# A change to a kernel

A Trainium2 kernel in Tile. Each change is traced through the code before it is run; then its result is given, and at the end why.

## The inputs

From the reference program:

~~~python
kernel_name = 'mk_adj_resnorm_d2_adj_512_6993a5'
def setup_inputs(seed: int = 0):
    np.random.seed(seed)
    _w = jnp.asarray
    def _rec_inputs():
        import jax
        import jax.numpy as jnp
        _gk = jax.random.key(seed)
        x = -0.000929 + 1 * jax.random.normal(jax.random.fold_in(_gk, 1), (64, 256, 512), jnp.float32)
        _a = jax.random.bernoulli(jax.random.fold_in(_gk, 2), 0.125, (256, 256))
        _a = jnp.logical_or(_a, jnp.swapaxes(_a, -1, -2))
        _a = jnp.logical_or(_a, jnp.eye(256, dtype=bool))
        adj = _a.astype(jnp.int32)
        return x, adj
    x, adj = _rec_inputs()
    def _L0_gnn_setup():
        import jax, jax.numpy as jnp
        import numpy as np
        B, K, DIN, DOUT = (32, 64, 512, 512)
        key = jax.random.key(seed)
        k1, k2, k3, k4 = jax.random.split(key, 4)
        x = jax.random.normal(k1, (B, K, DIN), dtype=jnp.float32)
        adj = jax.random.randint(k2, (K, K), 0, 2, dtype=jnp.int32)
        W = jax.random.normal(k3, (DOUT, 2 * DIN), dtype=jnp.float32) * 0.02
        b = jax.random.normal(k4, (DOUT,), dtype=jnp.float32) * 0.02
        return {'x': x, 'adj': adj, 'W': W, 'b': b}
    _L0_gnn_all = _L0_gnn_setup()
    _L0_gnn_in = {k: v for k, v in _L0_gnn_all.items() if k in ('W', 'b', )}
    del _L0_gnn_all
    def _L1_gnn_setup():
        import jax, jax.numpy as jnp
        import numpy as np
        D_MODEL = 512
        NUM_HEADS = 8
        D_HEAD = D_MODEL // NUM_HEADS
        B, N = (4, 2048)
        key = jax.random.key(seed)
        ks = jax.random.split(key, 10)
        s = 1.0 / np.sqrt(D_MODEL)
        inp = {'h': jax.random.normal(ks[0], (B, N, D_MODEL), dtype=jnp.float32), 'adj': jax.random.randint(ks[1], (N, N), 0, 2, dtype=jnp.int32), 'Wq': jax.random.uniform(ks[2], (D_MODEL, D_MODEL), jnp.float32, -s, s), 'bq': jax.random.uniform(ks[3], (D_MODEL,), jnp.float32, -s, s), 'Wk': jax.random.uniform(ks[4], (D_MODEL, D_MODEL), jnp.float32, -s, s), 'bk': jax.random.uniform(ks[5], (D_MODEL,), jnp.float32, -s, s), 'Wv': jax.random.uniform(ks[6], (D_MODEL, D_MODEL), jnp.float32, -s, s), 'bv': jax.random.uniform(ks[7], (D_MODEL,), jnp.float32, -s, s), 'Wo': jax.random.uniform(ks[8], (D_MODEL, D_MODEL), jnp.float32, -s, s), 'bo': jax.random.uniform(ks[9], (D_MODEL,), jnp.float32, -s, s)}
        return inp
    _L1_gnn_all = _L1_gnn_setup()
    _L1_gnn_in = {k: v for k, v in _L1_gnn_all.items() if k in ('Wq', 'bq', 'Wk', 'bk', 'Wv', 'bv', 'Wo', 'bo', )}
    del _L1_gnn_all
    return {
        "x": x,
        "adj": adj,
        "L0_gnn_W": _L0_gnn_in["W"],
        "L0_gnn_b": _L0_gnn_in["b"],
        "L1_gnn_Wq": _L1_gnn_in["Wq"],
        "L1_gnn_bq": _L1_gnn_in["bq"],
        "L1_gnn_Wk": _L1_gnn_in["Wk"],
        "L1_gnn_bk": _L1_gnn_in["bk"],
        "L1_gnn_Wv": _L1_gnn_in["Wv"],
        "L1_gnn_bv": _L1_gnn_in["bv"],
        "L1_gnn_Wo": _L1_gnn_in["Wo"],
        "L1_gnn_bo": _L1_gnn_in["bo"],
    }
~~~

## The kernel

This version passes the check below. Parts that the changes do not touch are left out, as marked.

~~~python
from contextlib import ExitStack
import concourse.bass as bass
import concourse.tile as tile
from concourse import mybir
from concourse.masks import make_identity
from concourse._compat import with_exitstack
F32 = mybir.dt.float32
F32R = mybir.dt.float32r
I32 = mybir.dt.int32
AF = mybir.ActivationFunctionType
ALU = mybir.AluOpType
AX = mybir.AxisListType
PSUM = bass.MemoryType.PSUM
P = 128
EPS = 1e-5
MASK = -3e38
LIMIT = 1e25
def load_weights(nc, pool, w, name):
    t = pool.tile([P, w.shape[0] // P, w.shape[1]], F32, tag=name, name=name)
    nc.scalar.dma_start(out=t, in_=w.rearrange("(c p) o -> p c o", p=P))
    return t
def transposed_graph(nc, a, aT, ident, pool, tag="tr"):
    NT = a.shape[1]
    for jc in range(NT):
        pt = pool.tile([P, 512], F32, tag=tag, name="pt_a")
        for it in range(NT):
            nc.tensor.transpose(pt[:, it * P:(it + 1) * P], a[:, it, jc * P:(jc + 1) * P], ident)
        nc.vector.tensor_copy(aT[:, jc, :], pt[:, :NT * P])
def layernorm(nc, small, mhalf, t):
    st = small.tile([P, 6], F32, tag="st", name="st")
    nc.vector.bn_stats(st, t)
    mv = small.tile([P, 2], F32, tag="mv", name="mv")
    nc.vector.bn_aggr(mv, st)
    ve = small.tile([P, 1], F32, tag="ve", name="ve")
    nc.vector.tensor_scalar(ve, mv[:, 1:2], EPS, None, ALU.add)
    rstd = small.tile([P, 1], F32, tag="rstd", name="rstd")
    nc.gpsimd.tensor_tensor(rstd, ve, mhalf, ALU.pow)
    nc.vector.tensor_scalar(t, t, mv[:, 0:1], rstd, ALU.subtract, ALU.mult)
def general_path(tc, x, adj, wiT, wjT, b0, wqT, bq, wkT, bk, wvT, bv, woT, bo, out):
    nc = tc.nc
    B, N, D = x.shape
    NT, NC, DH = N // P, D // P, 64
    with ExitStack() as ctx:
        const = ctx.enter_context(tc.tile_pool(name="g_const", bufs=1))
        work = ctx.enter_context(tc.tile_pool(name="g_work", bufs=1))
        small = ctx.enter_context(tc.tile_pool(name="g_small", bufs=2))
        psum = ctx.enter_context(tc.tile_pool(name="g_psum", bufs=2, space=PSUM))
        ident = const.tile([P, P], F32, name="g_ident")
        make_identity(nc, ident)
        mhalf = const.tile([P, 1], F32, name="g_mhalf")
# ... lines 51 to 55 left out
        for n, b in (("b0", b0), ("bv", bv), ("bo", bo)):
            bias[n] = const.tile([P, D], F32, name="g_" + n)
            nc.sync.dma_start(out=bias[n], in_=b.to_broadcast([P, D]))
        for n, b in (("bq", bq), ("bk", bk)):
            bias[n] = const.tile([P, NC], F32, name="g_" + n)
            nc.sync.dma_start(out=bias[n], in_=b)
        adj_i = const.tile([P, NT, N], I32, name="g_adj")
        nc.sync.dma_start(out=adj_i, in_=adj.rearrange("(t p) j -> p t j", p=P))
        a = const.tile([P, NT, N], F32, name="g_a")
        nc.vector.tensor_copy(a, adj_i)
        aT = const.tile([P, NT, N], F32, name="g_aT")
        transposed_graph(nc, a, aT, ident, psum)
        deg = const.tile([P, NT], F32, name="g_deg")
        nc.vector.tensor_reduce(deg, a, AX.X, ALU.add)
        maskb = const.tile([P, NT, N], F32, name="g_maskb")
        nc.vector.tensor_scalar(maskb, a, 0.0, MASK, ALU.is_equal, ALU.mult)
        with tc.For_i(0, B, 1) as i:
            xb = work.tile([P, NT, D], F32, tag="x", name="g_x")
            nc.sync.dma_start(out=xb, in_=x[bass.ds(i, 1)].rearrange("b (t p) d -> p (b t) d", p=P))
            xd = work.tile([P, NT, D], F32, tag="xd", name="g_xd")
            for t in range(NT):
                nc.vector.tensor_scalar(xd[:, t, :], xb[:, t, :], deg[:, t:t + 1], None, ALU.mult)
            def transposed(src, name):
                dst = work.tile([P, NC, N], F32, tag=name, name=name)
                for c in range(NC):
                    pt = psum.tile([P, 512], F32, tag="tr", name="g_pt")
                    for t in range(NT):
                        nc.tensor.transpose(pt[:, t * P:(t + 1) * P], src[:, t, c * P:(c + 1) * P], ident)
                    nc.scalar.copy(dst[:, c, :], pt[:, :N])
                return dst
            xdT = transposed(xd, "g_xdT")
            axT = work.tile([P, NC, N], F32, tag="axT", name="g_axT")
            for c in range(NC):
                pa = psum.tile([P, 512], F32, tag="mm", name="g_pa")
# ... lines 90 to 93 left out
            h = work.tile([P, NT, D], F32, tag="h", name="g_h")
            for t in range(NT):
                ts = slice(t * P, (t + 1) * P)
                po = psum.tile([P, 512], F32, tag="mm", name="g_po")
# ... lines 98 to 106 left out
            qT = work.tile([P, NC, N], F32, tag="qT", name="g_qT")
            kT = work.tile([P, NC, N], F32, tag="kT", name="g_kT")
            for dst, w, b in ((qT, wq_sb, bias["bq"]), (kT, wk_sb, bias["bk"])):
                for oc in range(NC):
                    pq = psum.tile([P, 512], F32, tag="mm", name="g_pq")
# ... lines 112 to 115 left out
            v = work.tile([P, NT, D], F32, tag="v", name="g_v")
            for t in range(NT):
                pv = psum.tile([P, 512], F32, tag="mm", name="g_pv")
# ... lines 119 to 122 left out
            aoT = work.tile([P, NC, N], F32, tag="aoT", name="g_aoT")
            for hd in range(2 * NC):
                pr, j = divmod(hd, 2)
                rows = slice(j * DH, (j + 1) * DH)
                ps = psum.tile([P, NT, N], F32, tag="sc", name="g_ps")
# ... lines 128 to 130 left out
                pe = work.tile([P, NT, N], F32, tag="pe", name="g_pe")
                nc.vector.scalar_tensor_tensor(pe, ps, 0.125, maskb, ALU.mult, ALU.add)
                nmax = small.tile([P, NT], F32, tag="nmax", name="g_nmax")
                nc.vector.tensor_reduce(nmax, pe, AX.X, ALU.max, negate=True)
                nc.vector.tensor_scalar(nmax, nmax, -MASK / 3, None, ALU.min)
                sums = small.tile([P, NT], F32, tag="sums", name="g_sums")
# ... lines 137 to 139 left out
                rs = small.tile([P, NT], F32, tag="rs", name="g_rs")
# ... lines 141 to 143 left out
                pT = work.tile([P, NT, N], F32, tag="pT", name="g_pT")
                for kc in range(NT):
                    pt = psum.tile([P, 512], F32, tag="tr", name="g_pt")
# ... lines 147 to 149 left out
                pav = psum.tile([P, 512], F32, tag="mm", name="g_pav")
# ... lines 151 to 154 left out
            for t in range(NT):
                po = psum.tile([P, 512], F32, tag="mm", name="g_po")
# ... lines 157 to 182 left out
):
    nc = tc.nc
    keep = ctx.enter_context(tc.tile_pool(name="keep", bufs=1))
    flag = keep.tile([P, 1], I32, name="flag")
# ... lines 187 to 191 left out
def unshifted_path(ctx, tc, flag, x, adj, wiT, wjT, b0, wqT, bq, wkT, bk, wvT, bv, woT, bo, out):
    nc = tc.nc
    B, N, D = x.shape
    NT = N // P
    NC = D // P
    DH = 64
    R = 32
    NB = 2
    NG = B // NB
    H = D // 2
    SLOTS = NB * NC // 2
    QSCALE = 0.125
    RING = 6
    UP, DOWN, LIFT = 1 + 2.0 ** -12, 1 - 2.0 ** -13, 2.0 ** 12
    assert NT == 2 and NC == 4
    const = ctx.enter_context(tc.tile_pool(name="const", bufs=1))
    p1 = ctx.enter_context(tc.tile_pool(name="p1", bufs=1))
    p2 = ctx.enter_context(tc.tile_pool(name="p2", bufs=2))
    p3 = ctx.enter_context(tc.tile_pool(name="p3", bufs=3))
    p5 = ctx.enter_context(tc.tile_pool(name="p5", bufs=5))
    stream = ctx.enter_context(tc.tile_pool(name="stream", bufs=RING))
    small = ctx.enter_context(tc.tile_pool(name="small", bufs=4))
    dram = ctx.enter_context(tc.tile_pool(name="dram", bufs=1, space=bass.MemoryType.DRAM))
    ps_s = ctx.enter_context(tc.tile_pool(name="ps_s", bufs=2, space=PSUM))
    ps_v = ctx.enter_context(tc.tile_pool(name="ps_v", bufs=1, space=PSUM))
    ps_m = ctx.enter_context(tc.tile_pool(name="ps_m", bufs=3, space=PSUM))
    def bank(name):
        return ps_m.tile([P, 512], F32, tag="mm", name=name)
    def score_banks(name):
        return ps_s.tile([P, 2, 512], F32, tag="sc", name=name)
    def score_bank(name):
        return score_banks(name)[:, 0, :]
    def value_bank(name):
        return ps_v.tile([P, 512], F32, tag="av", name=name)
    def in_order(ins):
        tc.keep_in_program_order(ins)
    def anywhere(ins):
        pass
    def matmul(*args, **kw):
        in_order(nc.tensor.matmul(*args, **kw))
    def transpose(*args):
        in_order(nc.tensor.transpose(*args))
    xh = {}
    def load_x(b):
        if b < B:
            xh[b] = p5.tile([P, NT, D], F32, tag="xh", name="xh")
            in_order(nc.sync.dma_start(out=xh[b], in_=x[b].rearrange("(t p) d -> p t d", p=P)))
    b_bc = p1.tile([P, D], F32, tag="spread", name="b_bc")
    xB, hB = {}, {}
    def load_xB(b):
        if b < B:
            xB[b] = p1.tile([P, N // R, P], F32, tag="xB", name="xB")
            for q in range(D // P):
                in_order(nc.sync.dma_start(out=xB[b][q * R:(q + 1) * R],
                                           in_=x[b][:, q * P:(q + 1) * P].rearrange("(r a) n -> r a n", r=R)))
    load_xB(0)
    factors = []
    raw_j = [p2.tile([P, 2, D], F32, tag="xhead", name="raw") for _ in range(2)]
    raw_i = [p1.tile([P, 2, D], F32, tag=t, name="raw") for t in ("xdiff", f"wj{NC - 1}")]
    adj_i = p2.tile([P, NT, N], I32, tag="pe", name="adj_i")
    for w, raw in ((wjT, raw_j), (wiT, raw_i)):
        for h in range(2):
            in_order(nc.sync.dma_start(out=raw[h], in_=w.rearrange("(p h c) o -> p h c o", h=2, c=2)[:, h]))
    xT, xP, hP, qT, kT, vv, aoT, aoP = ({} for _ in range(8))
    ident = p1.tile([P, P], F32, tag="unused", name="ident")
    make_identity(nc, ident)
    mhalf = const.tile([P, 1], F32, name="mhalf")
    nc.gpsimd.memset(mhalf, -0.5)
    ones = const.tile([P, P], F32, name="ones")
    nc.gpsimd.memset(ones, 1.0)
    rtot = const.tile([P, B, NC // 2], F32, name="rtot")
    etot = const.tile([P, B, NC], F32, name="etot")
    graph = const.tile([P, NT, N], F32R, name="graph")
    maskT = const.tile([P, NT, N], F32, name="maskT")
    degb = const.tile([P, NT, D], F32, name="degb")
    a = p2.tile([P, NT, N], F32, tag="pe", name="a")
    aT = p2.tile([P, NT, N], F32, tag="pk", name="aT")
    deg = const.tile([P, NT], F32, tag="deg", name="deg")
    deg_up = const.tile([P, NT], F32, tag="deg_up", name="deg_up")
    def degrees():
        in_order(nc.vector.tensor_copy(a, adj_i))
        in_order(nc.vector.tensor_reduce(deg, a, AX.X, ALU.add))
        in_order(nc.vector.tensor_scalar(deg_up, deg, UP, None, ALU.mult))
    def turn_graph():
        both = score_banks("pt_a")
        for t in range(NT):
            for i in range(NT):
                transpose(both[:, t, i * P:(i + 1) * P], a[:, i, t * P:(t + 1) * P], ident)
        in_order(nc.scalar.copy(graph, both[:, :, :N]))
        in_order(nc.scalar.copy(aT, both[:, :, :N]))
    inexact = const.tile([P, 1], F32, name="inexact")
    def check_graph():
        exact = p2.tile([P, NT, N], F32, tag="hF", name="exact")
        in_order(nc.vector.tensor_tensor(exact, aT, graph.bitcast(F32), ALU.not_equal))
        in_order(nc.vector.tensor_reduce(inexact, exact.rearrange("p t n -> p (t n)"), AX.X, ALU.max))
        in_order(nc.vector.tensor_scalar(maskT, aT, 0.0, MASK, ALU.is_equal, ALU.mult))
    def degree_bias():
        for t in range(NT):
            in_order(nc.scalar.activation(degb[:, t, :], b_bc, AF.Identity, scale=deg[:, t:t + 1]))
    def add_bias(b):
        in_order(nc.gpsimd.tensor_tensor(xh[b], xh[b], degb, ALU.add))
    def load_bias(b, name):
        t = const.tile([P, NC], F32, tag=name, name=name)
        in_order(nc.sync.dma_start(out=t, in_=b))
        return t
    def channels(q):
        half, j = divmod(q, 2)
        return slice(j * DH + half * R, j * DH + (half + 1) * R)
    def chunk_sets(q, n=NC):
        if q < 2:
            return [(slice(0, n), slice(0, n))]
        return [(slice(i, n, 2), slice(1 - i, n, 2)) for i in range(2)]
    def load_wo(t, c0):
        w = woT.rearrange("(c p) o -> p c o", p=P)
        n = t.shape[1]
        for q in range(P // R):
            to = t[q * R:(q + 1) * R]
            if n == 1:
                in_order(nc.sync.dma_start(out=to, in_=w[channels(q), c0 ^ q // 2:(c0 ^ q // 2) + 1, :]))
            else:
                for i, j in chunk_sets(q, n):
                    in_order(nc.sync.dma_start(out=to[:, i], in_=w[channels(q), c0:c0 + n, :][:, j]))
    def small_loads():
        with nc.allow_non_contiguous_dma(reason="512 numbers, once"):
            for q in range(P // R):
                for i, j in chunk_sets(q):
                    in_order(nc.sync.dma_start(out=bv_t[q * R:(q + 1) * R, i],
                                               in_=bv.rearrange("r (c p) -> p (r c)", p=P)[channels(q), j]))
        in_order(nc.sync.dma_start(out=bo_bc, in_=bo.to_broadcast([P, D])))
        return load_bias(bq, "bq"), load_bias(bk, "bk")
    bv_t = const.tile([P, NC], F32, tag="bvt", name="bv_t")
    bo_bc = const.tile([P, D], F32, name="bo_bc")
    weights = {"wq": wqT, "wk": wkT, "wv": wvT, "wo": woT}
    kept = {name: dram.tile([NC, P, 3, D], F32, tag=name, name=name) for name in (*weights, "wi")}
    raws = {"wi": raw_i, "wj": raw_j}
    def load_raw(name, tiles):
        n = NC // len(tiles)
        for i, t in enumerate(tiles):
            if name == "wo":
                load_wo(t, n * i)
            else:
                w = weights[name].rearrange("(p c) o -> p c o", p=P)
                in_order(nc.sync.dma_start(out=t, in_=w[:, n * i:n * (i + 1), :]))
        raws[name] = tiles
    def raw_tile(tag):
        return [p1.tile([P, NC, D], F32, tag=tag, name="raw")]
    def pieces(name, j):
        n = NC // len(raws[name])
        if name in ("wq", "wk"):
            return [(slice(n * i, n * i + n), t[:, :, j * P:(j + 1) * P]) for i, t in enumerate(raws[name])]
        return [(slice(0, NC), raws[name][j // n][:, j % n, :].rearrange("p (c o) -> p c o", c=NC))]
    def spread_value_bias():
        spread = bias["wide"] = p1.tile([P, NC, P], F32, tag="spread", name="spread")
        in_order(nc.vector.tensor_copy(spread, bv_t.unsqueeze(2).to_broadcast([P, NC, P])))
# ... lines 346 to 349 left out
    def bring(several=1, left=1):
        for _ in range(several):
            if queue:
                name, j, first = queue.pop(0)
                f = stream.tile([P, 3, D], F32R, tag="factor", name="factor")
                coming.append(f)
                if first:
                    begin_make(f, name, j)
                    end_makes(left)
                else:
                    end_makes()
                    in_order(nc.scalar.dma_start(out=f.bitcast(F32), in_=kept[name][j]))
    def cut(f):
        return [f[:, i, :].rearrange("p (c o) -> p c o", c=NC) for i in range(3)]
    def begin_make(f, name, j):
        head, lift, diff = cut(f)
        low = lows.pop() if lows else p2.tile([P, NC, P], F32, tag="hF", name="low")
        for cs, raw in pieces(name, j):
            in_order(nc.scalar.activation(head[:, cs], raw, AF.Identity, scale=DOWN))
        for cs, raw in pieces(name, j):
            in_order(nc.gpsimd.tensor_tensor(low[:, cs], raw, head[:, cs].bitcast(F32), ALU.subtract))
        started.append((f, low, name, j))
    def end_makes(left=0):
        while len(started) > left:
            f, low, name, j = started.pop(0)
            head, lift, diff = cut(f)
            in_order(nc.scalar.activation(lift, low, AF.Identity, scale=LIFT))
            in_order(nc.vector.scalar_tensor_tensor(diff, low, LIFT, head.bitcast(F32), ALU.mult, ALU.subtract))
            if name != "wj":
                in_order(nc.sync.dma_start(out=kept[name][j], in_=f.bitcast(F32)))
    def make_first(name, j):
        f = p1.tile([P, 3, D], F32R, tag=f"wj{j if name == 'wj' else j % 2}", name="factor")
        if name == "wj":
            factors.append(f)
        begin_make(f, name, j)
        end_makes(1)
    def fold_value_bias():
        pb = bank("pb")
        for c in range(NC):
            matmul(pb, bias["wide"][:, c], raws["wo"][c][:, 0, :], start=(c == 0), stop=(c == NC - 1))
        in_order(nc.vector.tensor_add(bo_bc, pb, bo_bc))
    def norm_stats(t, order=anywhere):
        st = small.tile([P, 6], F32, tag="st", name="st")
        order(nc.vector.bn_stats(st, t))
        mv = small.tile([P, 2], F32, tag="mv", name="mv")
        order(nc.vector.bn_aggr(mv, st))
        ve = small.tile([P, 1], F32, tag="ve", name="ve")
        order(nc.vector.tensor_scalar(ve, mv[:, 1:2], EPS, None, ALU.add))
        below = small.tile([P, 1], F32, tag="below", name="below")
        order(nc.vector.tensor_scalar(below, mv[:, 0:1], -1.0, None, ALU.mult))
        rstd = small.tile([P, 1], F32, tag="rstd", name="rstd")
        order(nc.gpsimd.tensor_tensor(rstd, ve, mhalf, ALU.pow))
        return below, rstd
    def norm_apply(t, below, rstd, order=anywhere):
        shift = small.tile([P, 1], F32, tag="shift", name="shift")
        order(nc.scalar.activation(shift, below, AF.Identity, scale=rstd))
        order(nc.scalar.activation(t, t, AF.Identity, bias=shift, scale=rstd))
    def norm(t, order=anywhere):
        norm_apply(t, *norm_stats(t, order), order)
    def transposed(dst, blocks):
        in_order(nc.vector.transpose(dst.rearrange("p c (n a) -> p a c n", n=R),
                                     blocks.rearrange("p a (r c) -> p a c r", c=NC)))
    def turn_x(b, tag="xT"):
        if b < B:
            xT[b] = p1.tile([P, NC, N], F32, tag=tag, name="xT")
            transposed(xT[b], xB.pop(b))
    def x_head(b):
        if b < B:
            xP[b] = [p2.tile([P, NC, N], F32R, tag="xhead", name="x_head"), None, None]
            split_head(xP[b], xT[b])
    def x_diff(b):
        if b < B:
            xP[b][2] = p1.tile([P, NC, N], F32R, tag="hD" if b % NB else "xdiff", name="x_diff")
            split_diff(xP[b], xT[b])
    def x_low(b):
        if b < B:
            xP[b][1] = p1.tile([P, NC, N], F32R, tag="hL" if b % NB else "xlow", name="x_low")
            split_low(xP[b], xT[b], nc.gpsimd)
    def x_least(b):
        if b < B:
            xP[b][2] = p1.tile([P, NC, N], F32R, tag="xdiff", name="x_diff")
            in_order(nc.scalar.activation(xP[b][2], xP[b][0].bitcast(F32), AF.Identity, scale=UP - 1))
    def x_less_low(b):
        if b < B:
            d = xP[b][2]
            in_order(nc.gpsimd.tensor_tensor(d, d.bitcast(F32), xP[b][1].bitcast(F32), ALU.subtract))
    class Layer0:
        def __init__(self, b, plain=False):
            self.b, self.plain, self.streamed = b, plain, None
            self.banks, self.stats, self.mj, self.hi, self.lo = {}, {}, {}, {}, {}
        def times(self, side, t, which=(0, 1, 2), kind="M"):
            raw, parts = (raw_j, factors) if side == "j" else (raw_i, self.streamed)
            if which[0] == 0:
                self.banks[side, t] = (bank("po"), None) if self.plain else pair(kind)
            X, Y = self.banks[side, t]
            if self.plain:
                for c in ((0, 1), (2,), (3,))[which[0]] if len(which) == 1 else range(NC):
                    matmul(X, xT[self.b][:, c, t * P:(t + 1) * P], raw[c // 2][:, c % 2, :], start=(c == 0),
                           stop=(c == NC - 1))
                return
            for n in which:
                for c in range(NC):
                    rows_of_product((X, Y), xP[self.b], t, parts[c], c, (n,))
        def graph_half(self, t, which=(0, 1, 2)):
            self.times("j", t, which)
        def take_x(self, t):
            m = self.mj[t] = p3.tile([P, D], F32, tag="mj", name="mj")
            in_order(nc.scalar.activation(m, self.banks["j", t][0], AF.Identity, scale=1.0 if self.plain else UP))
        def take_y(self, t):
            if not self.plain:
                in_order(nc.vector.tensor_add(self.mj[t], self.banks["j", t][1], self.mj[t]))
        def take(self, t):
            self.take_x(t)
            self.take_y(t)
        def cut_up(self, t):
            m = self.mj.pop(t)
            self.hi[t] = p2.tile([P, D], F32R, tag="hi", name="hi")
            self.lo[t] = p3.tile([P, D], F32R, tag="mj", name="lo")
            in_order(nc.scalar.copy(self.hi[t], m))
            in_order(nc.vector.tensor_tensor(self.lo[t], m, self.hi[t].bitcast(F32), ALU.subtract))
        def own_half(self, t, which=(0, 1, 2), kind="M"):
            self.times("i", t, which if len(which) == 1 else (0, 2, 1), kind)
            if len(which) > 1 or which[0] == 2:
                self.add_own(t)
        def add_own(self, t):
            r = xh[self.b][:, t, :]
            for src, d in zip(self.banks["i", t], (deg if self.plain else deg_up, deg)):
                if src is not None:
                    in_order(nc.vector.scalar_tensor_tensor(r, src, d[:, t:t + 1], r, ALU.mult, ALU.add))
        def neighbours(self):
            self.pa = score_banks("pa")
            for n, (part, j) in enumerate((part, j) for part in (self.hi, self.lo) for j in (1, 0)):
                for i in (1, 0):
                    matmul(self.pa[:, i, :], graph[:, j, i * P:(i + 1) * P], part[j],
                           start=(n == 0), stop=(n == 2 * NT - 1))
        def add(self, t):
            r = xh[self.b][:, t, :]
            in_order(nc.vector.tensor_add(r, self.pa[:, t, :], r))
        def stat(self, t):
            self.stats[t] = norm_stats(xh[self.b][:, t, :], in_order)
        def give(self, t):
            norm_apply(xh[self.b][:, t, :], *self.stats[t], in_order)
    def direct_steps(b):
        k = {}
        stats = {}
        def left(t, h):
            return xT[b][:, 2 * h:2 * h + 2, t * P:(t + 1) * P]
        def graph_half(h):
            if h == 0:
                k["mj"] = score_banks("po")
            for t in (1, 0):
                for c in range(2):
                    matmul(k["mj"][:, t, :], left(t, h)[:, c, :], raw_j[h][:, c, :],
                           start=(h == 0 and c == 0), stop=(h == 1 and c == 1))
        def own_half(t):
            k["mi", t] = bank("po")
            for h in range(2):
                for c in range(2):
                    matmul(k["mi", t], left(t, h)[:, c, :], raw_i[h][:, c, :], start=(h == 0 and c == 0),
                           stop=(h == 1 and c == 1))
        def halves(t):
            if t == 1:
                k["hi"] = {i: p2.tile([P, D], F32R, tag="hi", name="hi") for i in (1, 0)}
                k["lo"] = {i: p3.tile([P, D], F32R, tag="mj", name="lo") for i in (1, 0)}
            in_order(nc.scalar.copy(k["hi"][t], k["mj"][:, t, :]))
            in_order(nc.vector.tensor_tensor(k["lo"][t], k["mj"][:, t, :], k["hi"][t].bitcast(F32), ALU.subtract))
        def add_own(t):
            r = xh[b][:, t, :]
            in_order(nc.vector.scalar_tensor_tensor(r, k["mi", t], deg[:, t:t + 1], r, ALU.mult, ALU.add))
        def neighbours():
            k["pa"] = score_banks("pa")
            for n, (part, j) in enumerate((part, j) for part in ("hi", "lo") for j in (1, 0)):
                for i in (1, 0):
                    matmul(k["pa"][:, i, :], graph[:, j, i * P:(i + 1) * P], k[part][j],
                           start=(n == 0), stop=(n == 2 * NT - 1))
        def add(t):
            r = xh[b][:, t, :]
            in_order(nc.vector.tensor_add(r, k["pa"][:, t, :], r))
        def stat(t):
            stats[t] = norm_stats(xh[b][:, t, :], in_order)
        def give(t):
            norm_apply(xh[b][:, t, :], *stats[t], in_order)
        return graph_half, own_half, halves, add_own, neighbours, add, stat, give
    def three(tags):
        return [p1.tile([P, NC, NB * N], F32R, tag=t, name=t) for t in tags]
    def new_h(g):
        hP[g] = three(("hA", "hL", "hD"))
    def split_head(parts, src):
        in_order(nc.scalar.activation(parts[0], src, AF.Identity, scale=DOWN))
    def split_diff(parts, src):
        in_order(nc.vector.scalar_tensor_tensor(parts[2], parts[0].bitcast(F32), UP, src, ALU.mult, ALU.subtract))
    def split_low(parts, src, engine):
        in_order(engine.tensor_tensor(parts[1], src, parts[0].bitcast(F32), ALU.subtract))
    def split_three(parts, src, engine):
        split_head(parts, src)
        split_diff(parts, src)
        split_low(parts, src, engine)
    def cut_parts(parts, cs, cols):
        return [m if m is None else m[:, cs, cols] for m in parts]
    h_cols = {}
    def send_h(b, t):
        i = b % NB
        if t == 1:
            h_cols[b] = dram.tile([NT, D // P, P, P], F32, tag=f"h{i}", name="h_cols")
        in_order(nc.sync.dma_start(out=h_cols[b][t].rearrange("q p n -> p q n"),
                                   in_=xh[b][:, t, :].rearrange("p (q n) -> p q n", n=P)))
    def fetch_h(b, t):
        hB[b, t] = p1.tile([P, P // R, P], F32, tag=f"hB{t}", name="hB")
        in_order(nc.sync.dma_start(out=hB[b, t].rearrange("p a n -> p (a n)"),
                                   in_=h_cols[b][t].rearrange("q (r a) n -> (q r) (a n)", r=R)))
    def turn_h(b, t):
        g, i = divmod(b, NB)
        if i == 0 and t == 1:
            new_h(g)
        hF = p2.tile([P, NC, P], F32, tag="hF", name="hF")
        transposed(hF, hB.pop((b, t)))
        cols = slice(i * N + t * P, i * N + (t + 1) * P)
        return cut_parts(hP[g], slice(0, NC), cols), hF
    def h_transpose(b, t):
        g, i = divmod(b, NB)
        if i == 0 and t == 1:
            new_h(g)
        pt = bank("pt_h").rearrange("p (c n) -> p c n", c=NC)
        for c in range(NC):
            transpose(pt[:, c, :], xh[b][:, t, :].rearrange("p (n c) -> p c n", c=NC)[:, c, :], ident)
        cols = slice(i * N + t * P, i * N + (t + 1) * P)
        split_three(cut_parts(hP[g], slice(0, NC), cols), pt, nc.vector)
    def add_output_bias(b):
        in_order(nc.gpsimd.tensor_tensor(xh[b], xh[b], bo_bc.unsqueeze(1).to_broadcast([P, NT, D]), ALU.add))
    def pair(kind):
        if kind == "S":
            both = score_banks("pxy")
            return both[:, 0, :], both[:, 1, :]
        return bank("px"), value_bank("py") if kind == "A" else bank("py")
    def rows_of_product(banks, parts, t, f, c, which=(0, 1, 2)):
        X, Y = banks
        head, low, diff = (d[:, c, t * P:(t + 1) * P] for d in parts)
        first, end = c == 0, c == NC - 1
        for n in which:
            if n == 0:
                matmul(X, head, f[:, 0, :], start=first, stop=False, skip_group_check=True)
            elif n == 1:
                matmul(Y, diff, f[:, 2, :], start=first, stop=end, skip_group_check=True)
            else:
                matmul(X, low, f[:, 1, :], start=False, stop=end, skip_group_check=True)
    def cols_product(banks, parts, f):
        X, Y = banks
        head, low, diff = parts
        f = f.rearrange("p k (c o) -> p k c o", c=NC)
        for c in range(NC):
            matmul(X, f[:, 0, c, :], head[:, c, :], start=(c == 0), stop=False, skip_group_check=True)
        for c in range(NC):
            matmul(Y, f[:, 2, c, :], diff[:, c, :], start=(c == 0), stop=(c == NC - 1), skip_group_check=True)
        for c in range(NC):
            matmul(X, f[:, 1, c, :], low[:, c, :], start=False, stop=(c == NC - 1), skip_group_check=True)
    def qk_step(g, store, tag, bias, m, kind):
        def run():
            if m == 0:
                store[g] = p1.tile([P, NC, NB * N], F32, tag=tag, name=tag)
            X, Y = banks = pair(kind)
            cols_product(banks, hP[g], coming.pop(0))
            dst = store[g][:, m, :]
            in_order(nc.scalar.activation(dst, X, AF.Identity, bias=bias[:, m:m + 1], scale=UP))
            in_order(nc.vector.tensor_add(dst, Y, dst))
            bring()
        return run
    def v_evict(g, i, t, banks):
        X, Y = banks
        dst = vv[g][:, i, t, :]
        in_order(nc.scalar.activation(dst, X, AF.Identity, scale=UP))
        in_order(nc.vector.tensor_add(dst, Y, dst))
    def v_step(g, i, t, kind, last):
        def run():
            if g not in vv:
                vv[g] = p1.tile([P, NB, NT, D], F32, tag="v", name="v_sb")
            banks = pair(kind)
            for c in range(NC):
                rows_of_product(banks, hP[g], NT * i + t, coming[0 if last else c], c)
                if last:
                    coming.pop(0)
                    if c == 1:
                        bring(2, 9)
            v_evict(g, i, t, banks)
            if last:
                bring(2)
        return run
    def v_pair(g, i, kinds, last):
        def run():
            if g not in vv:
                vv[g] = p1.tile([P, NB, NT, D], F32, tag="v", name="v_sb")
            banks = {t: pair(kinds[t]) for t in (1, 0)}
            if last:
                for t in (1, 0):
                    for c in range(NC):
                        rows_of_product(banks[t], hP[g], NT * i + t, coming[0 if t == 0 else c], c)
                        if t == 0:
                            coming.pop(0)
                            bring()
                    v_evict(g, i, t, banks[t])
            else:
                for c in range(NC):
                    for t in (1, 0):
                        rows_of_product(banks[t], hP[g], NT * i + t, coming[c], c)
                for t in (1, 0):
                    v_evict(g, i, t, banks[t])
        return run
    def o_steps(g, early, turn):
        banks = {}
        r = {n: xh[NB * g + n // NT][:, n % NT, :] for n in range(NB * NT)}
        def times(n, cs, which):
            for c in cs:
                rows_of_product(banks[n], early if n < NT and c < 2 else aoP[g], n, coming[c], c, which)
        def add_x(n):
            in_order(nc.vector.scalar_tensor_tensor(r[n], banks[n][0], UP, r[n], ALU.mult, ALU.add))
        def add_y(n):
            in_order(nc.vector.tensor_add(r[n], banks[n][1], r[n]))
        def begin():
            banks[0] = pair("M")
            times(0, (0, 1), (0, 1, 2))
        def go_on():
            times(0, (2, 3), (0, 1))
        def own():
            banks[1] = pair("S")
            times(1, (0, 1), (0, 1, 2))
            times(0, (2, 3), (2,))
            times(1, (2, 3), (0, 1))
            times(1, (2, 3), (2,))
        def adds(n):
            add_x(n)
            add_y(n)
# ... lines 680 to 699 left out
    def finish_steps(g):
        rows = [(b, t) for b in (NB * g, NB * g + 1) for t in range(NT)]
        stats = {}
        def take(i):
            for b, t in rows[i:i + NT]:
                stats[b, t] = norm_stats(xh[b][:, t, :], in_order)
        def apply(i):
            for b, t in rows[i:i + NT]:
                norm_apply(xh[b][:, t, :], *stats[b, t], in_order)
            b = rows[i][0]
            in_order(nc.sync.dma_start(out=out[b].rearrange("(t p) d -> p t d", p=P), in_=xh[b]))
        return [lambda: take(0), lambda: apply(0), lambda: take(NT), lambda: apply(NT)]
    def scores(g, w):
# ... lines 713 to 720 left out
        def exponentials(pair_up=True):
            pe = p2.tile([P, 2, NT, N], F32, tag="pe", name="pe")
            in_order(nc.vector.tensor_add(
                pe.rearrange("p j t q -> p j (t q)"), ps.rearrange("p j t q -> p j (t q)"),
                maskT.rearrange("p t q -> p (t q)").unsqueeze(1).to_broadcast([P, 2, NT * N])))
            flat = pe.rearrange("p j t q -> p (j t q)")
            in_order(nc.scalar.activation(flat, flat, AF.Exp, scale=QSCALE,
                                          accum_out=etot[:, NB * g + i, pr:pr + 1]))
            made[g, w] = pe, p2.tile([P, 2, N], F32, tag="pk", name="pk")
            if pair_up:
                add_pairs(g, w)
        return exponentials
    def add_pairs(g, w):
        pe, pk = made[g, w]
        in_order(nc.gpsimd.tensor_tensor(pk, pe[:, :, 0, :], pe[:, :, 1, :], ALU.add))
# ... lines 736 to 738 left out
    def target(g, w):
        i, pr = divmod(w, NC)
        return aoT[g][:, pr // 2 * 2:pr // 2 * 2 + 2, i * N:(i + 1) * N]
    def values(g, w):
        i, pr = divmod(w, NC)
        if w == 0:
            aoT[g] = p1.tile([P, NC, NB * N], F32, tag="aoT", name="aoT")
        pp = w % 2
        if pp == 0:
            pavs[g] = value_bank("pav").rearrange("p (r q) -> p r q", r=2)
        pe, _ = made[g, w]
        for kc in range(NT):
            for q in range(P // R):
                d0 = 2 * pr * DH + channels(q).start
                matmul(pavs[g][q * R:(q + 1) * R, pp ^ (q // 2), :], vv[g][:, i, kc, d0:d0 + R], pe[:, q % 2, kc, :],
                       start=(kc == 0), stop=(kc == NT - 1), tile_position=(0, q * R))
    def multiply():
        while products:
            d, spread = products.pop()
            in_order(nc.gpsimd.tensor_tensor(d, d, spread, ALU.mult))
    def divide_two(g, w, apart=False):
        dst = target(g, w)
        last = w == NB * NC - 1 and g < NG - 1
        in_order(nc.scalar.copy(dst, pavs[g]))
        i, pr = divmod(w, NC)
        end = divide(dst, [made.pop((g, w - 1))[1], made.pop((g, w))[1]],
                     rtot[:, NB * g + i, pr // 2:pr // 2 + 1], last, last or g == NG - 1 and w == 3)
        return end if apart else end()
    def total(rden, total_out):
        unused = p1.tile([P, N], F32, tag="unused", name="unused")
        in_order(nc.scalar.activation(unused, rden, AF.Identity, accum_out=total_out))
    def divide_at_once(g, w):
        den = score_bank("den").rearrange("p (r q) -> p r q", r=2)
        pks = [made.pop((g, w - 1 + pp))[1] for pp in range(2)]
        for s in range(2):
            for q in range(P // R):
                matmul(den[q * R:(q + 1) * R, s, :], ones[:, :R], pks[s ^ (q // 2)][:, q % 2, :], start=True,
                       stop=True, tile_position=(0, q * R))
        inverses = p1.tile([P, 2, N], F32, tag="spread", name="rden")
        for pp in range(2):
            in_order(nc.vector.reciprocal(inverses[:, pp, :], den[:, pp, :]))
            in_order(nc.vector.tensor_mul(target(g, w)[:, pp, :], pavs[g][:, pp, :], inverses[:, pp, :]))
        return inverses
    def end_values(inverses):
        unused = p2.tile([P, 2, N], F32, tag="hi", name="unused")
        in_order(nc.scalar.activation(unused, inverses, AF.Identity, accum_out=rtot[:, B - 1, NC // 2 - 1:NC // 2]))
    def ao_parts(g, i, cs):
        cols = slice(i * N, (i + 1) * N)
        return cut_parts(aoP[g], cs, cols), aoT[g][:, cs, cols]
    def cut_early(g):
        both = p1.tile([P, 2, 2, N], F32R, tag="xlow", name="early")
        low = p1.tile([P, 2, N], F32R, tag="xdiff", name="early")
        return [both[:, 0], low, both[:, 1]], aoT[g][:, 0:2, :N]
    def divide(dst, pks, total_out, last, other):
        den = bank("den")[:, :N]
        for pp in range(2):
            for j in range(2):
                q = 2 * pp + j
                matmul(den[q * R:(q + 1) * R, :], ones[:, :R], pks[pp][:, j, :], start=True, stop=True,
                       tile_position=(0, q * R))
        def end():
            spread = (p3 if other else p1).tile([P, 2, N], F32, tag="mj" if other else "spread", name="spread")
            rden = spread[:, 0, :]
            in_order(nc.vector.reciprocal(rden, den))
            for half in range(2):
                issuer = nc.scalar if last and half else nc.sync
                in_order(issuer.dma_start(out=spread[half * DH:(half + 1) * DH, 1, :],
                                          in_=spread[(1 - half) * DH:(2 - half) * DH, 0, :]))
            products.append((dst, spread))
            if last:
                return lambda: total(rden, total_out)
            total(rden, total_out)
        return end
    def run(steps):
        for s in steps:
            s()
    def product_order():
        return [("wv", c) for c in range(NC)] + [(n, m) for m in range(NC) for n in ("wq", "wk")]
# ... lines 817 to 821 left out
    def projection_steps(g, kinds="", paired=True):
        if paired:
            v = [v_pair(g, 0, "MS", False), v_pair(g, 1, "AS", True)]
        else:
            v = [v_step(g, i, t, kinds[NT * i + t], (i, t) == (NB - 1, 0)) for i in range(NB) for t in range(NT)]
        q, k = ([qk_step(g, store, tag, bias, m, kinds[m]) for m in range(NC)]
                for store, tag, bias, kinds in ((qT, "qT", bq_sb, "SSSM"), (kT, "kT", bk_sb, "MMMA")))
        return v, q, k
    warm = value_bank("warm")
    for _ in range(24):
# ... lines 832 to 841 left out
    load_raw("wk", [p5.tile([P, NT, D], F32, tag="xh", name="raw") for _ in range(2)])
# ... lines 843 to 846 left out
    spare_lows = p1.tile([P, NC, NC, P], F32, tag="qT", name="lows")
# ... lines 848 to 870 left out
    mj1(1)
    bring(3, 9)
    turn_x(2, "xT")
    load_xB(3)
    halves1(1)
    halves1(0)
    bring(1, 9)
    mi1(1)
    own1(1)
# ... lines 880 to 884 left out
    load_raw("wo", [p.tile([P, 1, D], F32, tag=t, name="raw") for p, t in ((p2, "hi"), (p3, "mj")) for _ in range(2)])
    end_makes()
    add_bias(2)
    v, q_, k = projection_steps(0, "SMSM", False)
    first, second = Layer0(2, True), Layer0(3, True)
    add1(1)
    stat1(1)
# ... lines 892 to 903 left out
    bring(2)
# ... lines 905 to 916 left out
    for g in range(NG - 1):
        b1, b2, b3 = NB * (g + 1), NB * (g + 1) + 1, NB * (g + 2)
        every, upper, lower = slice(0, NC), slice(0, 2), slice(2, NC)
        load_x(b3)
        load_xB(b3)
        if g == 0:
            fold_value_bias()
            add_output_bias(0)
            add_output_bias(1)
            add_bias(b2)
            for c in range(NC - 1):
                make_first("wi", c)
# ... lines 929 to 937 left out
        else:
            first.streamed = second.streamed = coming[1:1 + NC]
            k[NC - 1]()
            x_low(b2)
            first.graph_half(0, (0, 2, 1))
            first.take(0)
            x_diff(b2)
            first.own_half(1, kind="S")
            first.own_half(0, kind="S")
# ... lines 947 to 950 left out
        run([scores(g, 2), scores(g, 3)])
        second.own_half(1)
        second.own_half(0)
        if g:
            for _ in range(NC):
                coming.pop(0)
                bring()
        values(g, 2)
        values(g, 3)
        multiply()
        early = cut_early(g)
        split_head(*early)
        divide_two(g, 3)
        now, later = scores(g, 4), scores(g, 5)
        now()
        second.graph_half(1, (0, 2, 1))
        second.take_x(1)
        later()
        second.take_y(1)
        split_diff(*early)
        split_low(*early, nc.gpsimd)
        first.neighbours()
        second.graph_half(0, (0, 2, 1))
        second.cut_up(1)
        first.add(1)
        first.add(0)
        second.take(0)
        first.stat(1)
        second.cut_up(0)
        first.give(1)
        send_h(b1, 1)
        values(g, 4)
        values(g, 5)
# ... lines 984 to 988 left out
        aoP[g] = three(("qT", "kT"))
        aoP[g].insert(1, None)
        begin, go_on, own, adds, others = o_steps(g, early[0], lambda t: turn_h(b2, t))
        begin()
        second.neighbours()
        split_head(*ao_parts(g, 0, lower))
        invert()
        split_diff(*ao_parts(g, 0, lower))
        first.stat(0)
        first.give(0)
        fetch_h(b1, 1)
        send_h(b1, 0)
        second.add(1)
        second.add(0)
# ... lines 1003 to 1005 left out
        split_low(*ao_parts(g, 0, lower), nc.gpsimd)
        go_on()
        multiply()
        total_up = divide_two(g, 7)
        own()
        split_head(*ao_parts(g, 1, upper))
        fetch_h(b1, 0)
        second.stat(1)
        second.give(1)
        h11 = turn_h(b1, 1)
        split_head(*h11)
        split_diff(*ao_parts(g, 1, upper))
        split_low(*ao_parts(g, 1, upper), nc.gpsimd)
        multiply()
        send_h(b2, 1)
        second.stat(0)
        second.give(0)
        adds(0)
        h10 = turn_h(b1, 0)
        split_head(*ao_parts(g, 1, lower))
        split_head(*h10)
        split_diff(*ao_parts(g, 1, lower))
        split_low(*ao_parts(g, 1, lower), nc.gpsimd)
        fetch_h(b2, 1)
        split_low(*h11, nc.gpsimd)
        split_diff(*h11)
        split_diff(*h10)
        split_low(*h10, nc.vector)
        send_h(b2, 0)
        adds(1)
        total_up()
        fetch_h(b2, 0)
        if g == 0:
            for c in range(NC):
                make_first("wj", c)
            end_makes()
        first, second = Layer0(b3) if b3 < B else None, Layer0(b3 + 1)
        v, q_, k = projection_steps(g + 1)
        end = finish_steps(g)
        others()
        turn_x(b3)
        load_xB(b3 + 1)
        v[0]()
        x_head(b3)
        x_low(b3)
        v[1]()
        x_diff(b3)
        run([end[0], q_[0], end[1], k[0], end[2], q_[1]])
        turn_x(b3 + 1)
        if first:
            first.graph_half(1, (0, 2, 1))
            first.take(1)
        run([end[3], k[1]])
        load_x(b3 + 1)
        add_output_bias(b1)
        if g + 2 < NG:
            add_bias(b3)
        run([q_[2]])
        add_output_bias(b2)
        x_head(b3 + 1)
        if first:
            first.cut_up(1)
        run([k[2], q_[3]])
        if g + 2 < NG:
            add_bias(b3 + 1)
        run([scores(g + 1, 0), scores(g + 1, 1)])
        if g + 2 == NG:
            k[3]()
    g = NG - 1
    wo_sb = p1.tile([P, NC, D], F32, tag="hA", name="wo_sb")
    load_wo(wo_sb, 0)
    outs = {}
    def project(i, t, chunks):
        if chunks[0] == 0:
            outs[i, t] = bank("po")
        for c in chunks:
            matmul(outs[i, t], aoT[g][:, c, i * N + t * P:i * N + (t + 1) * P], wo_sb[:, c, :],
                   start=(c == 0), stop=(c == NC - 1))
    def finish(i, t):
        b = NB * g + i
        r = xh[b][:, t, :]
        nc.vector.tensor_add(r, outs[i, t], r)
        norm(r)
        nc.sync.dma_start(out=out[b].rearrange("(t p) d -> p t d", p=P)[:, t, :], in_=r)
    last = NB * NC - 1
    for w in range(last + 1):
        values(g, w)
# ... lines 1093 to 1109 left out
    rhi = const.tile([P, 1], F32, tag="rhi", name="rhi")
    nc.vector.tensor_reduce(rhi, rtot.rearrange("p b c -> p (b c)"), AX.X, ALU.add)
    ehi = const.tile([P, 1], F32, tag="ehi", name="ehi")
    nc.vector.tensor_reduce(ehi, etot.rearrange("p b c -> p (b c)"), AX.X, ALU.add)
    nc.vector.tensor_scalar(rhi, rhi, LIMIT, None, ALU.is_le)
    good = const.tile([P, 1], F32, tag="good", name="good")
# ... lines 1116 to 1120 left out
def kernel(x, adj, L0_gnn_W, L0_gnn_b, L1_gnn_Wq, L1_gnn_bq, L1_gnn_Wk, L1_gnn_bk,
# ... lines 1122 to 1127 left out
    D = x.shape[-1]
    W = np.asarray(L0_gnn_W)
# ... lines 1130 to 1146 left out
    for name, a in ins.items():
        arrays[f"in_{name}_dram"] = a
        args.append(nc.dram_tensor(f"in_{name}_dram", a.shape, mybir.dt.from_np(a.dtype), kind="ExternalInput").ap())
    args.append(nc.dram_tensor("out_dram", x.shape, F32, kind="ExternalOutput").ap())
# ... lines 1151 to 1155 left out
~~~

## The check

Each version is built for the chip and then run in the instruction-level simulator with its race detector on. The run must end, and the outputs must be finite and agree with the reference within bounds. A version can fail by a data race, a semaphore race, a deadlock, NaN or inf, wrong values, a read of memory that it has not written, or a refusal by the build. The simulator fills memory that was never written with NaN and refuses most reads of bytes that still belong to an earlier tile. Tile gives a tile its slot at its first write; tiles of one tag take their slots in the order in which the code first writes them, while other ready work may be reordered; a deadlock over slots is found when the kernel is built.

## Change 1, to the kernel above

~~~diff
--- before.py
+++ after.py
@@ -201,7 +201,7 @@
     H = D // 2
     SLOTS = NB * NC // 2
     QSCALE = 0.125
-    RING = 6
+    RING = 7
     UP, DOWN, LIFT = 1 + 2.0 ** -12, 1 - 2.0 ** -13, 2.0 ** 12
     assert NT == 2 and NC == 4
     const = ctx.enter_context(tc.tile_pool(name="const", bufs=1))
@@ -210,7 +210,8 @@
     p3 = ctx.enter_context(tc.tile_pool(name="p3", bufs=3))
     p5 = ctx.enter_context(tc.tile_pool(name="p5", bufs=5))
     stream = ctx.enter_context(tc.tile_pool(name="stream", bufs=RING))
-    small = ctx.enter_context(tc.tile_pool(name="small", bufs=4))
+    small = ctx.enter_context(tc.tile_pool(name="small", bufs=3))
+    brief = ctx.enter_context(tc.tile_pool(name="brief", bufs=2))
     dram = ctx.enter_context(tc.tile_pool(name="dram", bufs=1, space=bass.MemoryType.DRAM))
     ps_s = ctx.enter_context(tc.tile_pool(name="ps_s", bufs=2, space=PSUM))
     ps_v = ctx.enter_context(tc.tile_pool(name="ps_v", bufs=1, space=PSUM))
@@ -246,7 +247,7 @@
                                            in_=x[b][:, q * P:(q + 1) * P].rearrange("(r a) n -> r a n", r=R)))
     load_xB(0)
     factors = []
-    raw_j = [p2.tile([P, 2, D], F32, tag="xhead", name="raw") for _ in range(2)]
+    raw_j = [p1.tile([P, 2, D], F32, tag=t, name="raw") for t in ("xhead", "xlow")]
     raw_i = [p1.tile([P, 2, D], F32, tag=t, name="raw") for t in ("xdiff", f"wj{NC - 1}")]
     adj_i = p2.tile([P, NT, N], I32, tag="pe", name="adj_i")
     for w, raw in ((wjT, raw_j), (wiT, raw_i)):
@@ -389,11 +390,11 @@
             matmul(pb, bias["wide"][:, c], raws["wo"][c][:, 0, :], start=(c == 0), stop=(c == NC - 1))
         in_order(nc.vector.tensor_add(bo_bc, pb, bo_bc))
     def norm_stats(t, order=anywhere):
-        st = small.tile([P, 6], F32, tag="st", name="st")
+        st = brief.tile([P, 6], F32, tag="st", name="st")
         order(nc.vector.bn_stats(st, t))
-        mv = small.tile([P, 2], F32, tag="mv", name="mv")
+        mv = brief.tile([P, 2], F32, tag="mv", name="mv")
         order(nc.vector.bn_aggr(mv, st))
-        ve = small.tile([P, 1], F32, tag="ve", name="ve")
+        ve = brief.tile([P, 1], F32, tag="ve", name="ve")
         order(nc.vector.tensor_scalar(ve, mv[:, 1:2], EPS, None, ALU.add))
         below = small.tile([P, 1], F32, tag="below", name="below")
         order(nc.vector.tensor_scalar(below, mv[:, 0:1], -1.0, None, ALU.mult))
@@ -415,7 +416,7 @@
             transposed(xT[b], xB.pop(b))
     def x_head(b):
         if b < B:
-            xP[b] = [p2.tile([P, NC, N], F32R, tag="xhead", name="x_head"), None, None]
+            xP[b] = [p1.tile([P, NC, N], F32R, tag="hA" if b % NB else "xhead", name="x_head"), None, None]
             split_head(xP[b], xT[b])
     def x_diff(b):
         if b < B:
@@ -938,6 +939,7 @@
         else:
             first.streamed = second.streamed = coming[1:1 + NC]
             k[NC - 1]()
+            x_head(b2)
             x_low(b2)
             first.graph_half(0, (0, 2, 1))
             first.take(0)
@@ -1012,27 +1014,27 @@
         fetch_h(b1, 0)
         second.stat(1)
         second.give(1)
+        split_diff(*ao_parts(g, 1, upper))
+        split_low(*ao_parts(g, 1, upper), nc.gpsimd)
         h11 = turn_h(b1, 1)
         split_head(*h11)
-        split_diff(*ao_parts(g, 1, upper))
-        split_low(*ao_parts(g, 1, upper), nc.gpsimd)
         multiply()
         send_h(b2, 1)
+        adds(0)
         second.stat(0)
-        second.give(0)
-        adds(0)
-        h10 = turn_h(b1, 0)
         split_head(*ao_parts(g, 1, lower))
-        split_head(*h10)
         split_diff(*ao_parts(g, 1, lower))
         split_low(*ao_parts(g, 1, lower), nc.gpsimd)
+        second.give(0)
         fetch_h(b2, 1)
+        adds(1)
+        h10 = turn_h(b1, 0)
+        split_head(*h10)
         split_low(*h11, nc.gpsimd)
         split_diff(*h11)
         split_diff(*h10)
         split_low(*h10, nc.vector)
         send_h(b2, 0)
-        adds(1)
         total_up()
         fetch_h(b2, 0)
         if g == 0:
@@ -1062,7 +1064,6 @@
             add_bias(b3)
         run([q_[2]])
         add_output_bias(b2)
-        x_head(b3 + 1)
         if first:
             first.cut_up(1)
         run([k[2], q_[3]])
~~~

### Trace

1. The diff, hunk by hunk.
- `RING` goes from 6 to 7: one more `factor` slot in `stream`.
- `small` drops from 4 to 3 bufs. A new pool `brief` has 2 bufs.
- `raw_j` moves from two slots of `p2` tag `xhead` to `p1` tags `xhead` and `xlow`, one slot each.
- `st`, `mv` and `ve` move from `small` to `brief`.
- `x_head` takes `p1` tag `hA` for odd b and `p1` tag `xhead` for even b.
- `x_head(b2)` is added after `k[NC - 1]()` in the `else` branch.
- At the end of a group, `split_diff`/`split_low` of the upper aoP columns, `adds(0)`, `adds(1)`, `second.give(0)` and the h10 turn are reordered.
- `x_head(b3 + 1)` is removed from the tail of the loop body.

2. Space, since SBUF is nearly full. `stream` adds 3*512*4 = 6144 B. `xhead` was 2*4096 B and is now 4096 B, so it saves 4096 B. Assuming 32 B per small tile, `small` was 6 tags * 4 * 32 = 768 B and is now 3*3*32 + 3*2*32 = 480 B. The net change is +1760 B.

Totals by pool:
- `const`: 12288 B of large tiles (ones 512, rtot 512, etot 1024, graph 2048, maskT 2048, degb 4096, bo_bc 2048) plus about ten 32 B tiles, 12608 B.
- `p1`: spread 2048, xB 4096, xdiff 4096, wj0..3 24576, unused 1024, hA/hL/hD 24576, xlow 4096, xT 4096, qT/kT/v/aoT 32768, hB0/hB1 4096, xhead 4096, which is 109568 B.
- `p2`: pe 8192, pk 4096, hF 4096, hi 4096, which is 20480 B.
- `p3` 6144, `p5` 20480, `stream` 43008, `small` and `brief` 480, `keep` 32.

The sum is 212800 B. The Trainium skill's SBUF page gives about 208 KiB usable, so hardly anything remains. Left-out lines may add small tiles. The printed lines fit, with no refusal shown.

3. The small tiles. Each `norm_stats` call writes `st`, `mv` and `ve` and reads each one within the same call. `below` and `rstd` live until `norm_apply`. In `finish_steps`, `take(0)` makes two pairs and `apply(0)` consumes both before `take(NT)`, so two live pairs fit three slots. In the reordered tail, `second.stat(1)`/`give(1)` precede `second.stat(0)`/`give(0)`, with one pair alive. No cycle there.

4. `x_head` for odd b in `hA`. For g >= 1 the old `hA` tile is `hP[g][0]`, whose last printed reader is the fourth `qk_step` for k, called by `k[NC - 1]()`. `x_head(b2)` comes just after it. For g = 1, b2 = 5 and `xT[5]` was written by `turn_x(b3 + 1)` in g = 0. The first printed reader of `xP[5]` follows: `x_low(b2)`. The next `hA` tile is made by `new_h(g + 1)` in `turn_h(b1, 1)`, after `second.graph_half(0, ...)`, the last reader of `xP[b2]`. Writer before reader, and old readers before the new tile: closed on the printed lines.

5. `raw_j[0]` in `xhead`. The next `xhead` tile is `x_head(4)`, after `v[0]()` in the tail of g = 0. The last readers of `raw_j[0]` are `make_first("wj", 0)` and `("wj", 1)`, placed before that under `if g == 0`. That order is sound.

6. `raw_j[1]` in `xlow`: which tile takes this single slot next, and do all reads of `raw_j[1]` come before it? Users of `xlow` are `x_low` for even b and `cut_early`, with `both = p1.tile([P, 2, 2, N], F32R, tag="xlow", ...)`. The call `early = cut_early(g)` is at loop-body level, so it runs at g = 0. Its first write is `split_head(*early)`, an ACT activation into `both[:, 0]`, issued through `in_order`.

7. Readers of `raw_j[1]` after that point at g = 0. `second` is `Layer0(3, True)`. `second.graph_half(1, (0, 2, 1))` follows, and its plain branch runs `raw[c // 2][:, c % 2, :]` with `raw = raw_j`, so c = 2 and 3 read `raw_j[1]`. `second.graph_half(0, (0, 2, 1))` reads it again. Then at the end of g = 0, `make_first("wj", c)` runs. `raws` holds `"wj": raw_j`, n = 4 // 2 = 2, so j = 2 and 3 read `raws["wj"][1]`, once in `nc.scalar.activation(head[:, cs], raw, ...)` on ACT and once in the Pool subtraction.

8. Could `raws["wj"]` point elsewhere by then? The printed `load_raw` would look up `weights[name]`, and `weights` has no `wj` key, so that function cannot replace it. Even with `make_first` set aside, the two plain `graph_half` calls use the closure name `raw_j` directly.

9. The cycle. The new `xlow` tile gets its slot only when `raw_j[1]` is released, and a release depends on all accessors. One accessor is the ACT activation of `make_first("wj", 2)`. It is kept in program order behind `split_head(*early)` on ACT. `split_head(*early)` waits for the slot, and the slot waits for an ACT instruction behind it. The single buf gives no second slot. Before the change `raw_j` shared a tag only with `x_head`, whose first call is after the last `make_first("wj", ...)`, so this edge did not exist.

10. Does the `xdiff` tile of `cut_early` have the same trouble with `raw_i[0]`? Its readers are the direct steps, `second.own_half(1)`/`own_half(0)` and `make_first("wi", c)` for c = 0 and 1, all before `cut_early`. That one closes, and it shows the fault is particular to `raw_j[1]`.

11. The reordered tail. `split_diff` and `split_low` of the upper columns still follow their `split_head`. `adds(0)` and `adds(1)` follow `own()`, which fills banks 0 and 1, and `others()` comes later. `split_head(*h10)` precedes `split_diff(*h10)` and `split_low(*h10, nc.vector)`. Part of `o_steps` is left out, and nothing printed breaks.

12. Weighing. The narrow SBUF margin is only a possibility. The `xlow` cycle at g = 0 follows from printed lines on every schedule, because ACT order is pinned. The slot wait keeps the early data from overwriting `raw_j[1]`, so wrong values are not how it shows. The forecast is a deadlock over slots, found when the kernel is built.

Verdict before the run: it deadlocks (chance of passing: 4 in 100).

### Result

The version deadlocked.

~~~text
DeadlockException: Deadlock detected!
Tile early_909 (needed by I-911, InstActivation from kernel.py::539) is waiting for a slot of tag 'xlow' of pool 'p1' (bufs=1); all of that tag's slots are held by raw_101.
If the tiles on a line above must be live at the same time, raise bufs= for their tag or give some of them another tag.
  line 1152, in kernel: with tile_.TileContext(nc) as tc:
~~~

## Trying a fix

Steps 6, 7 and 9 found it: `early_909` is the `both` tile of `cut_early(0)`, and `raw_101` in `xlow` is `raw_j[1]`, still to be read by plain `graph_half` and `make_first("wj", 2)` and `("wj", 3)`. At g = 0 `both` needs a slot free over its life.

~~~diff
--- before.py
+++ after.py
@@ -788,5 +788,5 @@
         return cut_parts(aoP[g], cs, cols), aoT[g][:, cs, cols]
     def cut_early(g):
-        both = p1.tile([P, 2, 2, N], F32R, tag="xlow", name="early")
+        both = p1.tile([P, 2, 2, N], F32R, tag="xlow" if g else "wj2", name="early")
         low = p1.tile([P, 2, N], F32R, tag="xdiff", name="early")
         return [both[:, 0], low, both[:, 1]], aoT[g][:, 0:2, :N]
~~~

At g = 0 `both` borrows `wj2`; its printed readers end in `own()`, before `make_first("wj", 2)` writes that tag. `raw_j[1]` keeps `xlow` until the makes end, before `x_low(4)`. The tile needs 4096 B of a 6144 B slot, so the space total stands. The risks are a left-out tile still alive in `wj2`, and a hidden fault in the three-slot small tiles or the narrow SBUF margin. The printed order favours a pass. Chance of passing: 77 in 100.

The patched version passed the check.

The run confirms that `both` in `wj2` at g = 0 closes the cycle and that the narrow SBUF margin and the small pools suffice; the patched version was not run on a chip. It cures the fault and keeps the whole change. It gives up a little freedom: `make_first("wj", 2)` now waits for the readers of `both`. No printed place needs the same mend.

## Why change 1 failed

By the check's slot rules and Tile's releases, a slot of a bufs=1 tag is handed on only after every access to the old tile. A reader pinned by `in_order` on ScalarE behind the new tile's first write can never run. Before the change `raw_j` sat in two `p2` slots of `xhead`, which `cut_early` never asked for and `x_head` first wanted after the makes.

On a chip. The build stops while the instructions are being ordered, so no program exists and nothing reaches a chip.

The trace in hindsight. The forecast was right. Steps 6 to 9 decided it, and they hold: they name the tag, the waiting activation, the holder and the pinned ScalarE order. The message confirms the first three; the order is read from the code.

The byte sums recount: 212800 B, within the page's about 208 KiB, and +1760 B for the change. The patched version keeps the same pools, tags and slot sizes and was built, so the space doubt is settled.

Step 10's reader list for `raw_i[0]` leaves out the plain `first`, some of whose calls are likely in left-out lines. The patched version passed with that `xdiff` tile unchanged, so its conclusion stands.

Step 9 rests on `tc.keep_in_program_order`, whose body is not printed. Step 11 leans partly on left-out parts of `o_steps`. The patched version still has the reordered tail and the three `small` and two `brief` slots, and it passed with them.

To carry over. When a long-lived tile is moved to another single-slot tag, list every later tile of that tag and check that the old tile's last reader, through aliases such as `raws["wj"]`, comes before the new tile's first write. Where that reader can run only after that write, by the kept order of one engine or through a chain of waits across engines, the build deadlocks.
